# A change to a kernel

A Trainium2 kernel in raw Bass. Each change is traced through the code before it is run; then its result is given, and at the end why.

## The inputs

The reference program's inputs, by name, type and shape:

~~~text
L0_attn_x: float32 [16, 512, 256]
L0_attn_Wr: float32 [256, 256]
L0_attn_Wk: float32 [256, 256]
L0_attn_Wv: float32 [256, 256]
L0_attn_Wo: float32 [256, 256]
L0_attn_W1: float32 [1024, 256]
L0_attn_b1: float32 [1024]
L0_attn_W2: float32 [256, 1024]
L0_attn_b2: float32 [256]
L0_attn_ln1_g: float32 [256]
L0_attn_ln1_b: float32 [256]
L0_attn_ln2_g: float32 [256]
L0_attn_ln2_b: float32 [256]
L0_ffn_We: float32 [8, 256, 256]
L0_ffn_be: float32 [8, 256]
L0_ffn_Wg: float32 [256, 8]
L0_ffn_bg: float32 [8]
~~~

## The kernel

This version passes the check below. Parts that the changes do not touch are left out, as marked.

~~~python
import itertools
from contextlib import ExitStack
import concourse.bass as bass
from concourse import mybir
F32 = mybir.dt.float32
F32R = mybir.dt.float32r
U32 = mybir.dt.uint32
ALU = mybir.AluOpType
ACT = mybir.ActivationFunctionType
P = 128
B, T, D, F, E = 16, 512, 256, 1024, 8
STEPS = 16
N = STEPS * B
CHUNKS = T // STEPS
TILES = N // P
DK = D // P
FK = F // P
RKV_TILES = 3 * DK
EPS = 1e-5
# ... lines 20 to 29 left out
LAG_Y = 1
LAG_S = 3
LAG_Z = 5
LAG_M = 6
LAG_F = 7
LIF_BEATS = CHUNKS + 4
FIRST_STEADY = LAG_F
LAST_FULL = CHUNKS - 1 + LAG_Y
LAST_BEAT = CHUNKS - 1 + LAG_F
FIRST_TAIL = CHUNKS + LAG_S
C_B1, C_B2, C_G1, C_BE1 = 0, FK, FK + DK, FK + 2 * DK
# ... lines 41 to 50 left out
W2_PIECES = FK * D // PIECE
# ... lines 52 to 57 left out
TERM_SLOTS = E - 2
ROW_HH, ROW_LH, ROW_HL = 0, 32, 64
STACK = ROW_HL + E
STEADY = dict(y=(0, 1, 2, 3, 4), y_low=5, z_sum=5, spikes_h1=(), fin_sum=5,
              gate=(6, 7, 8, 9, 10, 11, 12, 13, 14, 15, 17, 19), add_e0=(18, 22),
              ln1_sum=8, ln1_stats=(9, 9), ln1_aggr=10, ln1_norm=12, x1_low=19,
# ... lines 64 to 83 stand in the diff
        self.k = k
    @property
    def edge(self):
        return self.k < FIRST_STEADY or self.k > LAST_FULL
    @property
    def split_y(self):
        return self.k >= FIRST_STEADY and self.has(LAG_RKV)
    @property
    def late(self):
        return self.k > LAST_FULL
    @property
    def ahead(self):
        return self.late and Beat(self.k - 1).late and self.has(LAG_S)
    @property
    def tail(self):
        return self.k >= FIRST_TAIL
    @property
    def last_m(self):
        return self.k == LAST_BEAT - LAG_F + LAG_M
    @property
    def early(self):
        return self.k < FIRST_STEADY
    @property
    def dve_spikes(self):
        return FK if self.edge else 0
    def value(self, per, lag, add=0):
        return per * (self.k - lag) + add
    def has(self, lag):
        return 0 <= self.k - lag < CHUNKS + (lag == LAG_X)
    def lif(self):
        return 0 <= self.k < LIF_BEATS
    def chunk(self, lag):
        return self.value(1, lag)
    def slot(self, lag, slots):
        return (self.k - lag) % slots
    def fills(self, add=0):
        done = lambda lag: min(max(self.k - lag, 0), CHUNKS)
        return 3 * done(LAG_RKV) + 4 * done(LAG_Y) + done(LAG_S) + add
    def w2_fills(self):
        return self.fills(-4 if Beat(self.k - 1).has(LAG_Y) else 0)
    def loads(self, lag, slots):
        return 16 * ((self.k - lag) // slots + 1)
def some(n):
    return n > 0
def build(nc, x_T, x_tok, w_rkv, w_o, w_1, w_2, w_e0, w_e, consts, out):
    with ExitStack() as ctx:
        def sb(name, shape, dt=F32):
            return ctx.enter_context(nc.sbuf_tensor(name, shape, dt))
        def sem(name):
            return ctx.enter_context(nc.semaphore(name))
# ... lines 134 to 146 left out
        neg_half = sb("neg_half", [P, TILES])
# ... lines 148 to 151 left out
        xa = sb("xa", [P, TILES, D])
# ... lines 153 to 156 left out
        x1n = sb("x1n", [P, TILES, D])
# ... lines 158 to 166 left out
        odd_sum = sb("odd_sum", [P, 2, TILES, D])
        acc = sb("acc", [P, 2, TILES, D])
        res = sb("res", [P, TILES, D])
# ... lines 170 to 179 left out
        stats = [sb(f"stats{i}", [P, TILES, 6]) for i in range(4)]
        mv = [sb(f"mv{i}", [P, TILES, 2]) for i in range(4)]
        veps = [sb(f"veps{i}", [P, TILES]) for i in range(4)]
        shift = [sb(f"shift{i}", [P, TILES]) for i in range(4)]
        rstd = [sb(f"rstd{i}", [P, TILES]) for i in range(4)]
        ps_proj = ctx.enter_context(nc.psum_tensor("ps_proj", [P, 2, 2, N], F32))
        ps_attn = ctx.enter_context(nc.psum_tensor("ps_attn", [P, 2, 256], F32))
        ps_zx = ctx.enter_context(nc.psum_tensor("ps_zx", [P, 2, 256], F32))
        ps_e0 = ctx.enter_context(nc.psum_tensor("ps_e0", [P, TILES, 512], F32))
        ps_e = ctx.enter_context(nc.psum_tensor("ps_e", [P, 2, TILES, D], F32))
        consts_loaded = sem("consts_loaded")
        wrkv_loaded = [sem(f"wrkv_loaded{f}") for f in range(3)]
        wrkv_hi_ready, wrkv_lo_ready = sem("wrkv_hi_ready"), sem("wrkv_lo_ready")
        x_hi_ready, x_lo_ready = sem("x_hi_ready"), sem("x_lo_ready")
        xt_lowered = sem("xt_lowered")
        bias_hi_ready, bias_lo_ready = sem("bias_hi_ready"), sem("bias_lo_ready")
        wo_loaded, wo_hi_ready, wo_lo_ready = sem("wo_loaded"), sem("wo_hi_ready"), sem("wo_lo_ready")
        y_hi_ready, y_lo_ready = sem("y_hi_ready"), sem("y_lo_ready")
        raw_loaded = [sem(f"raw_loaded{i}") for i in range(RAW_SLOTS)]
        split_hi, w1_low_ready, low_written = sem("split_hi"), sem("w1_low_ready"), sem("low_written")
        raw_lowered = [sem(f"raw_lowered{i}") for i in range(RAW_SLOTS)]
        xt_loaded = [sem("xt_loaded0"), sem("xt_loaded1")]
        xa_loaded, xb_loaded = sem("xa_loaded"), sem("xb_loaded")
        out_stored = sem("out_stored")
        vec_set, pool_set = sem("vec_set"), sem("pool_set")
        proj_filled, proj_read = sem("proj_filled"), sem("proj_read")
        lif = sem("lif")
        state_steps = sem("state_steps")
        y_steps, attn_done, ln1_steps = sem("y_steps"), sem("attn_done"), sem("ln1_steps")
        x1n_ready, x1T_done, x1_ready = sem("x1n_ready"), sem("x1T_done"), sem("x1_ready")
        x1_hi_ready, x1_lo_ready = sem("x1_hi_ready"), sem("x1_lo_ready")
        s1_ready = sem("s1_ready")
        z_ready, zT_done, xb_ready = sem("z_ready"), sem("zT_done"), sem("xb_ready")
        ln2_steps, ln3_steps = sem("ln2_steps"), sem("ln3_steps")
        x3T_done, x3_hi_ready, x3_lo_ready = sem("x3T_done"), sem("x3_hi_ready"), sem("x3_lo_ready")
        rstd_ready = [sem(f"rstd_ready{i}") for i in range(4)]
        e0_done, expert_done = sem("e0_done"), sem("expert_done")
        gate_steps, gexp_ready = sem("gate_steps"), sem("gexp_ready")
# ... lines 218 to 223 stand in the diff
        ADDED = 16 * (E // 2 - 1)
        GATES_DONE = 13
        def experts_of(fill):
            if fill == E - 2:
                return (E - 1,), range(TILES)
            first = 1 + 2 * (fill // TILES)
# ... lines 230 to 251 left out
        def bias_bank(k):
            return ps_attn if Beat(k).late else ps_zx
        def expert_bank(b, fill):
            if not b.tail:
                return ps_e[:, (b.slot(LAG_M, 2) * (E - 1) + fill) % 2]
            i = ((E - 1) * (b.k - FIRST_TAIL) + fill) % 4
# ... lines 258 to 264 stand in the diff
        block = ctx.enter_context(nc.Block())
        @block.sync
        def _(sp):
            def load_xt(b):
                if some(b.value(1, LAG_X + 1)):
                    sp.wait_ge(x_lo_ready, b.value(1, LAG_X + 1))
                s = b.slot(LAG_X, 2)
                sp.dma_start(xt[:, s], x_T[b.chunk(LAG_X)]).then_inc(xt_loaded[s], 16)
            def beat(b):
# ... lines 274 to 285 left out
                if b.k == LAG_X:
                    load_xt(Beat(LAG_X + 1))
                    sp.dma_start(cst[:], consts).then_inc(consts_loaded, 16)
                    sp.dma_start(wo[:], w_o).then_inc(wo_loaded, 16)
                if b.has(LAG_Y - 1):
                    if some(b.value(LN1_STEPS, LAG_Y, 1)):
                        sp.wait_ge(ln1_steps, b.value(LN1_STEPS, LAG_Y, 1))
                    sp.dma_start(xa[:], x_tok[b.chunk(LAG_Y - 1)]).then_inc(xa_loaded, 16)
                if b.has(LAG_Z - 1):
                    if some(b.value(LN2_STEPS, LAG_Z, LN2_STEPS)):
# ... lines 296 to 300 left out
        def _(pe):
            def split_product(dst, parts):
                mm, n = None, 3 * len(parts)
                i = 0
                for a_hi, a_lo, b_hi, b_lo in parts:
                    for lhs, rhs in ((a_hi, b_hi), (a_lo, b_hi), (a_hi, b_lo)):
                        mm = pe.matmul(dst, lhs, rhs, start=(i == 0), stop=(i == n - 1))
# ... lines 308 to 313 left out
            def rkv(b, f):
# ... lines 315 to 318 left out
                bank = proj_bank(b, f)
                for e in range(2):
# ... lines 321 to 323 left out
                    mm = split_product(ps_proj[:, bank, e, :],
                                       [(wrkv_hi[:, f, cols(k)], wrkv_lo[:, f, cols(k)], x_hi[:, k, :], x_lo[:, k, :])
                                        for k in range(DK)])
                mm.then_inc(proj_filled, 1)
            def attn(b):
# ... lines 329 to 333 left out
                if not b.split_y:
                    for j in range(TILES):
                        for k in range(DK):
                            mm = pe.matmul(ps_attn[:, j, :], y[:, k * N + j * P:k * N + (j + 1) * P],
                                           wo[:, k, :], start=(k == 0), stop=(k == DK - 1))
                else:
# ... lines 340 to 342 left out
                    for j in range(TILES):
                        def tile(k):
                            return slice(k * N + j * P, k * N + (j + 1) * P)
                        mm = split_product(ps_attn[:, j, :], [(y_hi[:, tile(k)], y_lo[:, tile(k)], wo_hi[:, k, :], wo_lo[:, k, :])
                                                              for k in range(DK)])
                mm.then_inc(attn_done, 1)
            def transpose4(dst, src_tile, done):
                for i in range(2):
                    for j in range(2):
                        mm = pe.transpose(dst[:, i, j * P:(j + 1) * P], src_tile(i, j), ident)
                mm.then_inc(done, 1)
# ... lines 354 to 359 left out
            def w2(b, fill):
                bank = proj_bank(b, fill)
                pe.wait_ge(s1_ready, b.value(FK, LAG_S, FK))
                for e in range(DK):
                    for ft in range(FK):
                        for part, wp in enumerate((w2_hi, w2_lo)):
                            c = ft * D + e * P
                            mm = pe.matmul(ps_proj[:, bank, e, :], wp[:, c:c + P], s1[:, ft, :],
                                           start=(ft == 0 and part == 0), stop=(ft == FK - 1 and part == 1))
                mm.then_inc(proj_filled, 1)
            def w1(b, fill0, groups):
                for f in groups:
                    bank = proj_bank(b, fill0 + f)
# ... lines 373 to 375 left out
                    for e in range(2):
                        for k in range(DK):
                            if f == 0 and e == 0:
                                pe.wait_ge(x1_hi_ready, b.value(DK, LAG_Y, k + 1))
                            for wp in (w1_hi, w1_lo):
                                pe.matmul(ps_proj[:, bank, e, :], wp[:, cols(k, e)], x1_hi[:, k, :],
# ... lines 382 to 384 left out
                        for k in range(DK):
                            if f == 0 and e == 0:
                                pe.wait_ge(x1_lo_ready, b.value(DK, LAG_Y, k + 1))
                            mm = pe.matmul(ps_proj[:, bank, e, :], w1_hi[:, cols(k, e)], x1_lo[:, k, :],
                                           start=False, stop=(k == DK - 1))
                    mm.then_inc(proj_filled, 1)
# ... lines 391 to 393 left out
            def expert0(b):
                pe.wait_ge(x3_lo_ready, b.value(1, LAG_M, 1))
                if some(b.value(2, LAG_M)):
                    pe.wait_ge(e0_added, b.value(2, LAG_M))
                for j in range(TILES):
                    mm = split_product(ps_e0[:, j, 0:D + E],
                                       [(*x3_tile(b, LAG_M, k, j), we0_hi[:, k * (D + E):(k + 1) * (D + E)],
                                         we0_lo[:, k * (D + E):(k + 1) * (D + E)]) for k in range(DK)])
                mm.then_inc(e0_done, 1)
            def expert(b, fill):
                if b.tail and (b.k > FIRST_TAIL or fill > 1):
                    if b.k == FIRST_TAIL and fill < 4:
                        pe.wait_ge(proj_read, b.fills())
                    elif b.last_m and fill == E - 2:
                        pe.wait_ge(last_added, fill - 4 - 1)
                    else:
                        pe.wait_ge(term_ready, b.value(E - 1, LAG_M, fill - 3))
                elif some(b.value(E - 1, LAG_M, fill - 1)):
                    pe.wait_ge(term_ready, b.value(E - 1, LAG_M, fill - 1))
                bank = expert_bank(b, fill)
                experts, tiles = experts_of(fill)
                rows = slice(experts[0] - 1, experts[-1])
                for j in tiles:
# ... lines 417 to 423 stand in the diff
                    pe.wait_ge(fin_steps, b.value(FIN_STEPS, LAG_F, 1))
                for j in range(TILES):
                    mm = pe.transpose(ps_attn[0:STACK, j, 0:P], gate_parts[:, j, :].bitcast(F32), ident)
                mm.then_inc(gateT_done, 1)
            def biases(b):
# ... lines 429 to 433 left out
                for j in range(TILES):
                    mm = pe.matmul(bias_bank(b.k)[:, j, :], gate_T[:, j, :], bias_stack[:], start=True, stop=True)
                mm.then_inc(bias_done, 1)
            def z_T(b):
                pe.wait_ge(z_ready, b.value(2, LAG_Z, 2))
                if Beat(b.k - 1).late:
                    pe.wait_ge(x3_lo_ready, b.value(1, LAG_Z))
                elif b.has(LAG_F):
                    pe.wait_ge(fin_steps, b.value(FIN_STEPS, LAG_F, 1))
# ... lines 443 to 450 left out
            def tail(b):
                for part in (0, 1, 2, 3):
                    expert(b, part)
                if b.last_m:
# ... lines 455 to 470 left out
            def beat(b):
                edge = b.edge
# ... lines 473 to 558 left out
        def _(act):
# ... lines 560 to 563 left out
            def to_lif(b, fill, col, tiles, bias, scale=1.0):
                bank = b.fills(fill) % 2
                dst = U[:, (b.k + 1) % 2, :, :]
                act.wait_ge(proj_filled, b.fills(fill + 1))
                if bias is None:
                    v = dst[:, :, col:col + tiles * B].rearrange("p t (g b) -> p g t b", b=B)
                    copy(v, ps_proj[:, bank, 0:tiles, :].rearrange("p g (t b) -> p g t b", b=B)).then_inc(proj_read, 1)
# ... lines 571 to 576 left out
            def read_x1(b):
# ... lines 578 to 585 left out
                for dst, done in ((x1_hi[:], x1_hi_ready), (x1[:, slot], x1_ready)):
                    for k in range(DK):
                        nc.scalar.activation(dst[:, k, :], ps_attn[:, k, :], ACT.Identity,
                                             bias=cst[:, C_BE1 + k:C_BE1 + k + 1],
                                             scale=cst[:, C_G1 + k:C_G1 + k + 1]).then_inc(done, 1)
            def read_expert(b, fill):
                act.wait_ge(expert_done, b.value(E - 1, LAG_M, fill + 1))
                experts, tiles = experts_of(fill)
                bank = expert_bank(b, fill)
                for e in experts:
                    if e == 1:
                        if some(b.value(FIN_STEPS, LAG_M + 1)):
                            act.wait_ge(fin_steps, b.value(FIN_STEPS, LAG_M + 1))
                    elif some(b.value(ADDED, LAG_M + 1, 16 * (e // 2))):
                        act.wait_ge(odd_added if e % 2 else even_added, b.value(ADDED, LAG_M + 1, 16 * (e // 2)))
                if fill == 0:
                    act.wait_ge(gate_steps, b.value(GATE_STEPS, LAG_M, GATES_DONE))
                for e in experts:
                    for j in tiles:
                        dst = odd_sum[:, b.slot(LAG_M, 2), j, :] if e == 1 else term[:, e - 2, j * D:(j + 1) * D]
                        src = bank[:, e - experts[0] if len(experts) == 2 else j, :]
                        last = nc.scalar.activation(dst, src, ACT.Identity,
                                                    scale=gate[:, b.slot(LAG_M, 2), j, e:e + 1])
                last.then_inc(term_ready, 1)
# ... lines 610 to 617 left out
            def normalised(ln, dst, src):
                for j in range(TILES):
                    last = nc.scalar.activation(dst[:, j, :], src[:, j, :], ACT.Identity,
                                                bias=shift[ln][:, j:j + 1], scale=rstd[ln][:, j:j + 1])
                return last
            def read_x3(b):
                act.wait_ge(x3T_done, b.value(1, LAG_Z, 1))
                if some(b.value(E - 1, LAG_Z + 2, E - 1)):
                    act.wait_ge(expert_done, b.value(E - 1, LAG_Z + 2, E - 1))
# ... lines 627 to 631 left out
            def high_y(b):
                if some(b.value(1, LAG_Y)):
# ... lines 634 to 639 left out
            def norm_x1(b):
                act.wait_ge(ln1_steps, b.value(LN1_STEPS, LAG_Y, LN1_STEPS))
                normalised(0, x1n, x1n).then_inc(x1n_ready, 1)
            def norm_x3(b):
# ... lines 644 to 646 left out
                if some(b.value(1, LAG_Z)):
                    act.wait_ge(x3T_done, b.value(1, LAG_Z))
                normalised(2, x3, w).then_inc(x3_ready, 1)
            def weigh(b):
                act.wait_ge(gate_steps, b.value(GATE_STEPS, LAG_M, 7))
                nc.scalar.activation(gexp[:], gdiff[:], ACT.Exp).then_inc(gexp_ready, 1)
            def turned_gates(b):
                act.wait_ge(gateT_done, b.value(1, LAG_M, 1))
                if some(b.value(1, LAG_M)):
# ... lines 656 to 661 stand in the diff
                act.dma_start(out[b.chunk(LAG_F)], res_of(b)[:]).then_inc(out_stored, 16)
            def tail(b):
                if b.has(LAG_M):
# ... lines 665 to 680 stand in the diff
                    leave(b)
            def beat(b):
                if b.tail:
                    tail(b)
                    return
                if b.k == LAG_M:
# ... lines 687 to 691 left out
                if b.has(LAG_RKV):
                    if b.has(LAG_Y):
                        act.wait_ge(y_steps, b.value(Y_STEPS, LAG_Y, Y_STEPS))
                    for f in range(3):
                        to_lif(b, f, 2 * f * B, 2, None)
                        if b.has(LAG_Y) and b.early and f == (0 if b.k == LAG_Y else 1):
# ... lines 698 to 708 left out
                if b.has(LAG_Y) and not b.early:
                    norm_x1(b)
                if b.has(LAG_Y) and b.early and b.k > LAG_Y:
# ... lines 712 to 733 left out
                if b.has(LAG_Y):
                    if b.has(LAG_S):
                        act.wait_ge(s1_ready, b.value(FK, LAG_S, FK))
# ... lines 737 to 748 left out
                if b.has(LAG_Z) and not b.early:
# ... lines 750 to 752 left out
                if b.has(LAG_M):
                    for part in ((2, 3) if b.early else (3,)):
                        read_expert(b, part)
# ... lines 756 to 762 left out
                if b.has(LAG_Z) and not b.early and not b.late:
# ... lines 764 to 775 left out
                    low_x(b)
                if b.has(LAG_M):
                    for part in (4, 5, 6):
                        read_expert(b, part)
                        if part == 4 and b.has(LAG_Z) and b.late:
                            read_x3(b)
# ... lines 782 to 788 stand in the diff
            def spikes_view(slot, tile, tiles):
                return U[:, slot, :, tile * B:(tile + tiles) * B]
            def lif_part(b, c0, c1):
                s = b.k % 2
                done = lif
                before = b.value(2 * STEPS, 0)
                def membrane(t):
                    if some(before + 2 * t):
                        dve.wait_ge(done, before + 2 * t)
                    v.scalar_tensor_tensor(out=U[:, s, t, c0:c1], in0=V[:, c0:c1], scalar=0.5,
                                           in1=U[:, s, t, c0:c1], op0=ALU.mult, op1=ALU.add).then_inc(done, 1)
                def reset(t):
                    dve.wait_ge(done, before + 2 * t + 1)
                    u = U[:, s, t, c0:c1]
                    v.scalar_tensor_tensor(out=V[:, c0:c1], in0=u, scalar=THRESHOLD, in1=u,
                                           op0=ALU.is_lt, op1=ALU.mult).then_inc(done, 1)
# ... lines 805 to 807 left out
            def z_sum(b, k):
                if k == 0:
                    if some(b.value(1, LAG_Z)):
# ... lines 811 to 813 left out
                v.scalar_tensor_tensor(out=z[:, k, :].rearrange("p (t b) -> p t b", b=B), in0=s2,
                                       scalar=THRESHOLD,
                                       in1=x1[:, b.slot(LAG_Z, 4), k, :].rearrange("p (t b) -> p t b", b=B),
                                       op0=ALU.is_ge, op1=ALU.add).then_inc(z_ready, 1)
            def state_step(b, n):
                batch, part = divmod(n, 2 + BATCH)
                steps = slice(BATCH * batch, BATCH * (batch + 1))
                if some(b.value(STATE_STEPS, 0, n)):
# ... lines 822 to 846 left out
            def y_stage(b, step):
# ... lines 848 to 853 left out
                for k in range(DK):
                    v.scalar_tensor_tensor(out=y[:, k * N:(k + 1) * N].rearrange("p (t b) -> p t b", b=B),
                                           in0=spikes_view((b.k - 1) % 2, k, 1), scalar=THRESHOLD,
                                           in1=h[:, :, k * B:(k + 1) * B],
                                           op0=ALU.is_ge, op1=ALU.mult).then_inc(y_steps, 1)
            def bn_stats(ln, j, src, steps):
                v.bn_stats(stats[ln][:, j, :], src).then_inc(steps, 1)
            def bn_aggr(b, ln, steps, per, lag, done):
                after(steps, per, lag, b, done)
                for j in range(TILES):
                    v.bn_aggr(mv[ln][:, j, :], stats[ln][:, j, :]).then_inc(steps, 1)
            def mean_shift(b, ln, steps, lag):
                dve.wait_ge(rstd_ready[ln], b.value(2, lag, 2))
                v.scalar_tensor_tensor(out=shift[ln][:], in0=mv[ln][:, :, 0], scalar=-1.0, in1=rstd[ln][:],
                                       op0=ALU.mult, op1=ALU.mult).then_inc(steps, 1)
            def ln1_sum(b):
# ... lines 870 to 873 left out
                v.tensor_tensor(x1n[:], xa[:], ps_attn[:], ALU.add).then_inc(ln1_steps, 1)
            def ln2_scale(b, j):
                if j == 0 and some(b.value(1, LAG_Z)):
                    dve.wait_ge(x3_ready, b.value(1, LAG_Z))
                v.scalar_tensor_tensor(out=w[:, j, :], in0=ps_zx[:, j, :], scalar=mv[1][:, j, 0:1],
                                       in1=ln2_gain, op0=ALU.subtract, op1=ALU.mult).then_inc(ln2_steps, 1)
            def ln2_add(b, j):
                v.scalar_tensor_tensor(out=w[:, j, :], in0=w[:, j, :], scalar=rstd[1][:, j:j + 1],
                                       in1=xb[:, j, :], op0=ALU.mult, op1=ALU.add).then_inc(ln2_steps, 1)
            def x1_low(b):
# ... lines 884 to 889 left out
            def x3_low(b):
                dve.wait_ge(x3_hi_ready, b.value(1, LAG_Z, 1))
                s = b.slot(LAG_Z, 2)
                if some(b.value(E - 1, LAG_Z + 2, E - 1)):
                    dve.wait_ge(expert_done, b.value(E - 1, LAG_Z + 2, E - 1))
                v.tensor_tensor(x3_lo[:, s], ps_zx[:], x3_hi[:, s].bitcast(F32),
                                ALU.subtract).then_inc(x3_lo_ready, 1)
            def gate_stage(b, step):
                gslot = b.slot(LAG_M, 2)
                chain = lambda n: after(gate_steps, GATE_STEPS, LAG_M, b, n)
# ... lines 900 to 923 left out
                if step == 5:
                    dve.wait_ge(gexp_ready, b.value(1, LAG_M, 1))
                    v.tensor_scalar(gden[:], gexp[:], -1.0, -1.0, ALU.mult, ALU.add).then_inc(gate_steps, 1)
                if step == 6:
                    chain(9)
                    v.reciprocal(gweight[:, :, 0], gden[:]).then_inc(gate_steps, 1)
                if step == 7:
                    chain(10)
                    v.tensor_tensor(gweight[:, :, 1], gexp[:], gweight[:, :, 0], ALU.mult).then_inc(gate_steps, 1)
                if step == 8:
                    chain(11)
                    both = lambda tile: tile[:].rearrange("p j k -> p (j k)").unsqueeze(2).to_broadcast([P, 2 * TILES, E])
                    chosen_rows = chosen[:].rearrange("p j k e -> p (j k) e")
                    v.tensor_tensor(chosen_rows, chosen_rows, both(gweight), ALU.mult).then_inc(gate_steps, 1)
                if step == 9:
                    chain(12)
                    if some(b.value(E - 1, LAG_M + 2, E - 1)):
                        dve.wait_ge(term_ready, b.value(E - 1, LAG_M + 2, E - 1))
                    v.tensor_tensor(gate[:, gslot], chosen[:, :, 0, :], chosen[:, :, 1, :],
                                    ALU.add).then_inc(gate_steps, 1)
                if step == 10:
                    chain(GATES_DONE)
                    if some(b.value(1, LAG_M)):
# ... lines 947 to 950 left out
                if step == 11:
                    chain(GATES_DONE + 1)
                    v.tensor_tensor(gate_parts[:, :, ROW_LH:ROW_LH + E], gate[:, gslot],
                                    gate_parts[:, :, 0:E].bitcast(F32), ALU.subtract).then_inc(gate_steps, 1)
            def add_e0(b, j):
                if j == 0:
                    dve.wait_ge(gate_steps, b.value(GATE_STEPS, LAG_M, GATES_DONE))
                    if some(b.value(FIN_STEPS, LAG_M + 1)):
                        dve.wait_ge(fin_steps, b.value(FIN_STEPS, LAG_M + 1))
                v.scalar_tensor_tensor(out=acc[:, b.slot(LAG_M, 2), j, :], in0=ps_e0[:, j, 0:D],
# ... lines 961 to 979 stand in the diff
                    if n > 0:
                        dve.wait_ge(first_added, fill - 1)
                    op = v.scalar_tensor_tensor(out=total[:, j, :], in0=bank[:, n, :],
                                                scalar=gate[:, b.slot(LAG_M, 2), j, e:e + 1], in1=total[:, j, :],
                                                op0=ALU.mult, op1=ALU.add)
                    if n == 0:
                        op.then_inc(first_added, 1)
                op.then_inc(last_added, 1)
            def fin_stage(b, step):
                chain = lambda n: after(fin_steps, FIN_STEPS, LAG_F, b, n)
                if step == 0:
                    dve.wait_ge(bias_done, b.value(1, LAG_F, 1))
                    dve.wait_ge(term_ready, b.value(E - 1, LAG_F, E - 1))
                    last_term = term[:, E - 3, 0:PIECE].rearrange("p (j d) -> p j d", j=TILES)
                    v.tensor_tensor(last_term, last_term, bias_bank(b.k - 1)[:], ALU.add).then_inc(fin_steps, 1)
# ... lines 995 to 1012 stand in the diff
            def split_w1(b, slot):
                if slot >= 0 and slot % 8 == 5 and slot // 8 < len(pieces_in(b.k - 1)):
                    p = pieces_in(b.k - 1)[slot // 8]
                    if not negated(p):
                        _, hi, lo, n = pieces_of(p)
# ... lines 1018 to 1020 left out
            def x_low_second():
                dve.wait_ge(x_hi_ready, 2)
                v.scalar_tensor_tensor(out=x_lo[:], in0=xt[:, 1], scalar=-1.0, in1=x_hi[:].bitcast(F32),
                                       op0=ALU.mult, op1=ALU.subtract).then_inc(x_lo_ready, 1)
            def bias_low():
                dve.wait_ge(bias_hi_ready, 1)
                rows = slice(ROW_HL, STACK)
                v.scalar_tensor_tensor(out=bias_stack[rows, :], in0=bias_raw[rows, :], scalar=-1.0,
                                   in1=bias_stack[rows, :].bitcast(F32), op0=ALU.mult, op1=ALU.subtract).then_inc(bias_lo_ready, 1)
            def next_sum(b):
                dve.wait_ge(lif, b.value(2 * STEPS, 0, 2 * STEPS))
                z_sum(Beat(b.k + 1), 0)
                z_sum(Beat(b.k + 1), 1)
            def tail(b):
# ... lines 1035 to 1039 left out
                if b.k == FIRST_TAIL:
                    fin_stage(b, 0)
# ... lines 1042 to 1083 left out
                if b.lif():
                    for step in (1, 2, 3):
                        fin_stage(b, step)
                else:
                    fin_stage(b, 4)
            def last_experts(b):
                fin_stage(b, 0)
# ... lines 1091 to 1098 left out
                fin_stage(b, 1)
                fin_stage(b, 2)
                add_expert(b, 4)
                fin_stage(b, 3)
                total = acc[:, b.slot(LAG_M, 2)]
                dve.wait_ge(second_added, 16)
                dve.wait_ge(last_added, 3)
                v.tensor_tensor(total, total, odd_sum[:, b.slot(LAG_M, 2)], ALU.add).then_inc(last_added, 1)
                add_expert(b, 5)
                fin_stage(b, 4)
                dve.wait_ge(bias_done, b.value(1, LAG_M, 1))
                dve.wait_ge(last_added, 5)
                v.tensor_tensor(total, total, bias_bank(b.k)[:], ALU.add).then_inc(last_added, 1)
                add_expert(b, 6)
            def side(b, slot):
                split_w1(b, slot)
                if b.k == 0 and slot == 2:
                    x_low_second()
# ... lines 1117 to 1123 stand in the diff
                        z_sum(b, 1)
                if b.has(LAG_Y):
                    for step in range(5):
                        if slot == at["y"][step]:
                            y_stage(b, step)
                if b.split_y and slot == at["y_low"]:
                    dve.wait_ge(y_hi_ready, b.k - FIRST_STEADY + 1)
                    v.tensor_tensor(y_lo[:], y, y_hi[:].bitcast(F32), ALU.subtract).then_inc(y_lo_ready, 1)
                if b.k == LAG_S and slot == STEPS:
                    dve.wait_ge(wo_hi_ready, 1)
                    v.tensor_tensor(wo_lo[:], wo[:], wo_hi[:].bitcast(F32), ALU.subtract).then_inc(wo_lo_ready, 1)
                if b.has(LAG_S) and b.dve_spikes:
                    for ft in range(FK):
                        if slot == at["spikes_h1"][ft]:
                            spikes_h1(b, ft)
                if b.has(LAG_F) and slot == (at["fin_sum"] if not b.late or Beat(b.k - 1).late else -1):
                    fin_stage(b, 0)
                if b.has(LAG_Z):
                    for j in range(TILES):
                        if slot == at["ln2_stats"][j]:
                            if j == 0:
                                dve.wait_ge(zT_done, b.value(1, LAG_Z, 1))
                            bn_stats(1, j, ps_zx[:, j, :], ln2_steps)
                    if slot == at["ln2_aggr"]:
                        bn_aggr(b, 1, ln2_steps, LN2_STEPS, LAG_Z, 2)
                if b.has(LAG_Y):
                    if slot == at["ln1_sum"]:
                        ln1_sum(b)
                    for j in range(TILES):
                        if slot == at["ln1_stats"][j]:
# ... lines 1154 to 1188 left out
                if b.has(LAG_Z) and slot == at["ln3_shift"]:
                    mean_shift(b, 2, ln3_steps, LAG_Z)
                if b.has(LAG_F):
                    if slot == at["fin_add"]:
                        fin_stage(b, 1)
                    if slot == at["fin_stats"]:
                        fin_stage(b, 2)
                    if slot == at["fin_aggr"]:
                        fin_stage(b, 3)
                if b.has(LAG_Z) and slot == at["x3_low"]:
                    x3_low(b)
                if slot == 2 * STEPS - 1 and Beat(b.k + 1).tail:
                    next_sum(b)
                if b.has(LAG_F) and slot == at["fin_shift"]:
                    fin_stage(b, 4)
            def lif_columns(b):
                has = [0 <= b.k - lag < CHUNKS for lag in (0, 2, 4)]
                edges = [0, COL_H1, COL_H2, COLS]
                return edges[has.index(True)], edges[3 - has[::-1].index(True)]
            def spikes_h1(b, ft):
                if ft == 0 and some(b.w2_fills()):
# ... lines 1210 to 1213 left out
            def beat(b):
                if 0 < b.k <= LIF_BEATS:
                    dve.wait_ge(lif, b.value(2 * STEPS, 0))
                if b.has(LAG_Z) and b.tail:
                    tail(b)
                    return
                if b.last_m:
# ... lines 1221 to 1228 stand in the diff
                    c0, c1 = lif_columns(b)
                    if some(b.fills()):
                        dve.wait_ge(proj_read, b.fills())
                    membrane, reset = lif_part(b, c0, c1)
                    for t in range(STEPS):
                        membrane(t)
# ... lines 1235 to 1244 left out
            v.scalar_tensor_tensor(out=x_lo[:], in0=xt[:, 0], scalar=-1.0, in1=x_hi[:].bitcast(F32),
                                   op0=ALU.mult, op1=ALU.subtract).then_inc(x_lo_ready, 1)
            for f in range(3):
                dve.wait_ge(wrkv_hi_ready, f + 1)
                v.scalar_tensor_tensor(out=wrkv_lo[:, f, :], in0=wrkv_raw[:, f, :], scalar=-1.0,
                                       in1=wrkv_hi[:, f, :].bitcast(F32),
                                       op0=ALU.mult, op1=ALU.subtract).then_inc(wrkv_lo_ready, 1)
# ... lines 1252 to 1254 left out
        def _(pool):
            g = nc.gpsimd
            def reciprocal_std(b, ln, steps, per, lag, done):
                pool.wait_ge(steps, b.value(per, lag, done))
                g.tensor_scalar(veps[ln][:], mv[ln][:, :, 1], EPS, None, ALU.add).then_inc(rstd_ready[ln], 1)
                pool.wait_ge(rstd_ready[ln], b.value(2, lag, 1))
                g.tensor_tensor(rstd[ln][:], veps[ln][:], neg_half[:], ALU.pow).then_inc(rstd_ready[ln], 1)
            def spikes_h1(b, part):
# ... lines 1263 to 1273 left out
            def lower_x(b):
                pool.wait_ge(x_hi_ready, b.value(1, LAG_X, 1))
                g.dma_start(xt[:, b.slot(LAG_X, 2)].rearrange("p k n -> p (k n)"),
                            x_hi[:].bitcast(F32).rearrange("p k n -> p (k n)"),
                            accum_op=ALU.add).then_inc(xt_lowered, 16)
            def lower_weight(p):
                _, hi, _, n = pieces_of(p)
                pool.wait_ge(split_hi, p + 1)
                g.dma_start(term[:, p % RAW_SLOTS, 0:n], hi.bitcast(F32), accum_op=ALU.add).then_inc(raw_lowered[p % RAW_SLOTS], 16)
            def add_even(b, lag, e):
# ... lines 1284 to 1288 left out
                g.dma_start(acc[:, b.slot(lag, 2)].rearrange("p j d -> p (j d)"), term[:, e - 2, 0:PIECE],
                            accum_op=ALU.add).then_inc(even_added, 16)
            def add_odd(b, lag, e):
# ... lines 1292 to 1294 left out
                if e == E - 1:
                    pool.wait_ge(fin_steps, b.value(FIN_STEPS, lag, 1))
                g.dma_start(odd_sum[:, b.slot(lag, 2)].rearrange("p j d -> p (j d)"), term[:, e - 2, 0:PIECE],
                            accum_op=ALU.add).then_inc(odd_added, 16)
            def add_bias(b):
                pool.wait_ge(xb_loaded, b.value(16, LAG_Z, 16))
                g.dma_start(xb[:], x_tok[b.chunk(LAG_Z)], accum_op=ALU.add).then_inc(xb_ready, 16)
            def beat(b):
# ... lines 1303 to 1311 left out
                if has_f:
                    add_even(b, LAG_F, 4)
                    add_odd(b, LAG_F, 5)
                if has_z and not b.late:
                    add_bias(b)
                if has_z and b.early:
# ... lines 1318 to 1322 left out
                if has_f:
                    add_even(b, LAG_F, 6)
                if has_z and not b.early and not b.late:
                    reciprocal_std(b, 1, ln2_steps, LN2_STEPS, LAG_Z, 4)
                if has_f:
                    add_odd(b, LAG_F, 7)
# ... lines 1329 to 1334 left out
                if b.late and Beat(b.k + 1).has(LAG_Z):
                    add_bias(Beat(b.k + 1))
                if has_f:
                    reciprocal_std(b, 3, fin_steps, FIN_STEPS, LAG_F, 6)
                if has_m:
                    add_odd(b, LAG_M, 3)
                if Beat(b.k + 1).tail:
                    add_even(b, LAG_M, 4)
                    add_odd(b, LAG_M, 5)
# ... lines 1344 to 1349 stand in the diff
                    add_even(b, LAG_F, 6)
                    add_odd(b, LAG_F, 7)
                if b.last_m:
                    pool.wait_ge(term_ready, b.value(E - 1, LAG_M, 2))
                    g.dma_start(odd_sum[:, b.slot(LAG_M, 2)].rearrange("p j d -> p (j d)"), term[:, 0, 0:PIECE],
                                accum_op=ALU.add).then_inc(second_added, 16)
                if b.has(LAG_Z):
                    reciprocal_std(b, 2, ln3_steps, LN3_STEPS, LAG_Z, 4)
                    add_even(b, LAG_M, 2)
                    if Beat(b.k + 1).has(LAG_Z):
                        add_bias(Beat(b.k + 1))
                if b.has(LAG_Z):
                    add_odd(b, LAG_M, 3)
                    add_even(b, LAG_M, 4)
                if b.k == FIRST_TAIL:
                    add_odd(b, LAG_M, 5)
                reciprocal_std(b, 3, fin_steps, FIN_STEPS, LAG_F, 6)
                if b.has(LAG_Z) and b.k > FIRST_TAIL:
                    add_odd(b, LAG_M, 5)
            g.memset(neg_half[:], -0.5).then_inc(pool_set, 1)
            pool.wait_ge(pool_set, 1)
            run_beats(beat)
def kernel(**inputs):
    import numpy as np
# ... lines 1374 to 1377 left out
    by_time = x.transpose(1, 0, 2).reshape(CHUNKS, N, D)
# ... lines 1379 to 1385 left out
    consts = np.concatenate([
        col(a["L0_attn_b1"], FK), col(a["L0_attn_b2"], DK), col(a["L0_attn_ln1_g"], DK),
        col(a["L0_attn_ln1_b"], DK), wide(a["L0_ffn_bg"]), wide(a["L0_ffn_bg"]),
        wide(np.arange(E, dtype=np.float32)), np.eye(P, dtype=np.float32),
        wide(a["L0_attn_ln2_g"]), wide(a["L0_attn_ln2_b"]), wide(a["L0_attn_ln2_b"]), bias_rows], axis=1)
    arrays = {
        "x_T": np.concatenate([by_time.transpose(0, 2, 1).reshape(CHUNKS, DK, P, N).transpose(0, 2, 1, 3),
                               np.zeros((1, P, DK, N), np.float32)]),
        "x_tok": by_time.reshape(CHUNKS, TILES, P, D).transpose(0, 2, 1, 3),
# ... lines 1395 to 1397 left out
        "w_2": k_first(a["L0_attn_W2"].T).reshape(P, FK * D),
# ... lines 1399 to 1412 left out
~~~

## The check

Each version is built for the chip and then run in the instruction-level simulator with its race detector on. The run must end, and the outputs must be finite and agree with the reference within bounds. A version can fail by a data race, a semaphore race, a deadlock, NaN or inf, wrong values, a read of memory that it has not written, or a refusal by the build. The simulator fills memory that was never written with NaN and refuses most reads of bytes that still belong to an earlier tile. The race detector takes semaphore waits and drains, with what follows from them, as order. Queue order serves between TensorE's matmuls and transposes, except in the row-tile case below; on another engine it does not order a compute instruction's write after an earlier compute instruction's read, whatever the distance. It also counts as data races, when nothing orders them, two engines on one PSUM bank and 32-partition quadrant, reads included; two matmuls from different row tiles of one tiling mode into one bank and quadrant; and two Pool instructions in which different Q7 cores both read or both write the same 16 partitions, the cores being counted from each operand's start partition. A wait on an engine's compute instruction covers its earlier compute instructions. Most reads of SBUF or PSUM bytes last written under another tensor's name are refused, padding included.

## Change 1, to the kernel above

~~~diff
--- before.py
+++ after.py
@@ -64,20 +64,21 @@
               ln2_stats=(11, 12), ln2_aggr=13, ln2_scale=(16, 17), ln2_add=19,
               ln3_stats=20, ln3_aggr=21, ln3_shift=24, x3_low=30,
               fin_add=24, fin_stats=25, fin_aggr=26, fin_shift=29)
-FILL = dict(z_sum=-1, y=(-1,) * 5, spikes_h1=(0, 1, 2, 3, 3, 5, 6, 8), fin_sum=-1,
+FILL = dict(z_sum=-1, y=(-1,) * 5, spikes_h1=(-1,) * FK, fin_sum=-1,
             gate=(4, 5, 6, 7, 8, 10, 10, 11, 11, 12, 24, 26), add_e0=(13, 14),
-            ln1_sum=4, ln1_stats=(5, 6), ln1_aggr=7, ln1_norm=10, x1_low=17,
+            ln1_sum=1, ln1_stats=(2, 3), ln1_aggr=4, ln1_norm=7, x1_low=17,
             ln2_stats=(0, 0), ln2_aggr=1, ln2_scale=(5, 6), ln2_add=9,
             ln3_stats=10, ln3_aggr=11, ln3_shift=15, x3_low=28,
             fin_add=24, fin_stats=25, fin_aggr=26, fin_shift=31)
+FILL_S = dict(FILL, spikes_h1=(0, 1, 2, 3, 3, 5, 6, 8), ln1_sum=4, ln1_stats=(5, 6), ln1_aggr=7, ln1_norm=10)
 FIRST_Y = dict(FILL, ln1_sum=6, ln1_stats=(7, 8), ln1_aggr=9, ln1_norm=13)
-X1_LOW = {1: 23, 2: 18, 3: 21, 4: 21, 6: 17}
+X1_LOW = {1: 23, 3: 19, 4: 21, 6: 15}
 DRAIN = dict(z_sum=-1, y=(-1,) * 5, spikes_h1=(-1,) * FK, fin_sum=9,
              gate=(-1, -1, -1, -1, 0, 1, 2, 3, 4, 4, 6, 7), add_e0=(11, 12),
              ln1_sum=-1, ln1_stats=(-1, -1), ln1_aggr=-1, ln1_norm=4, x1_low=-1,
              ln2_stats=(0, 1), ln2_aggr=2, ln2_scale=(3, 5), ln2_add=8,
-             ln3_stats=9, ln3_aggr=10, ln3_shift=14, x3_low=23,
-             fin_add=17, fin_stats=18, fin_aggr=19, fin_shift=31)
+             ln3_stats=9, ln3_aggr=10, ln3_shift=16, x3_low=25,
+             fin_add=20, fin_stats=21, fin_aggr=22, fin_shift=31)
 LAST_S = dict(DRAIN, ln3_shift=18, fin_add=22, fin_stats=23, fin_aggr=24, x3_low=26)
 class Beat:
     def __init__(self, k):
@@ -218,6 +219,8 @@
         gateT_done, gateT_ready, bias_done = sem("gateT_done"), sem("gateT_ready"), sem("bias_done")
         e0_added, term_ready = sem("e0_added"), sem("term_ready")
         first_added, last_added, second_added = sem("first_added"), sem("last_added"), sem("second_added")
+        tile_done, tile_steps = [sem(f"tile_done{j}") for j in range(TILES)], [sem(f"tile_steps{j}") for j in range(TILES)]
+        tile_rstd, tile_left = [sem(f"tile_rstd{j}") for j in range(TILES)], [sem(f"tile_left{j}") for j in range(TILES)]
         even_added, odd_added = sem("even_added"), sem("odd_added")
         fin_steps, x3_ready, res_ready = sem("fin_steps"), sem("x3_ready"), sem("res_ready")
         Y_STEPS, LN1_STEPS, LN2_STEPS, LN3_STEPS, GATE_STEPS, FIN_STEPS = 2, 6, 8, 5, 15, 7
@@ -258,7 +261,7 @@
             first = (FIRST_TAIL - LAG_M) * (E - 1) % 2
             return ps_e[:, (first + i) % 2] if i < 2 else ps_proj[:, i - 2]
         def res_of(b):
-            return x1n if b.k == LAST_BEAT else res
+            return x1n if b.k == LAST_BEAT else xa if b.k == FIRST_TAIL else res
         def run_beats(beat):
             for k in range(LAG_X, LAST_BEAT + 1):
                 beat(Beat(k))
@@ -417,7 +420,10 @@
                     dst = bank if len(experts) == 2 else bank[:, j:j + 1, :]
                     mm = split_product(dst, [(*x3_tile(b, LAG_M, k, j), we_hi[:, rows, k * D:(k + 1) * D],
                                               we_lo[:, rows, k * D:(k + 1) * D]) for k in range(DK)])
-                mm.then_inc(expert_done, 1)
+                    if b.last_m and len(experts) == 1:
+                        mm.then_inc(tile_done[j], 1)
+                if len(experts) == 2 or not b.last_m:
+                    mm.then_inc(expert_done, 1)
             def gates_T(b):
                 pe.wait_ge(gate_steps, b.value(GATE_STEPS, LAG_M, GATE_STEPS))
                 if Beat(b.k - 1).late:
@@ -656,6 +662,14 @@
                     act.wait_ge(bias_done, b.value(1, LAG_M))
                 copy(gate_T[:], ps_attn[0:STACK, :, 0:P]).then_inc(gateT_ready, 1)
             def leave(b):
+                if b.k == LAST_BEAT:
+                    for j in range(TILES):
+                        act.wait_ge(tile_steps[j], 4)
+                        nc.scalar.activation(x1n[:, j, :], x1n[:, j, :], ACT.Identity, bias=shift[3][:, j:j + 1],
+                                             scale=rstd[3][:, j:j + 1]).then_inc(tile_left[j], 1)
+                        act.wait_ge(tile_left[j], 1)
+                        act.dma_start(out[b.chunk(LAG_F)][:, j, :], x1n[:, j, :]).then_inc(out_stored, 16)
+                    return
                 act.wait_ge(fin_steps, b.value(FIN_STEPS, LAG_F, FIN_STEPS))
                 normalised(3, res_of(b), res_of(b)).then_inc(res_ready, 1)
                 act.wait_ge(res_ready, b.value(1, LAG_F, 1))
@@ -665,16 +679,17 @@
                     weigh(b)
                     for part in (0, 1):
                         read_expert(b, part)
-                if b.k == FIRST_TAIL + 1:
-                    leave(Beat(FIRST_TAIL))
                 if b.has(LAG_Z):
-                    for part in (2, 3, 4):
+                    for part in (2, 3):
                         read_expert(b, part)
                     norm_x3(b)
                 if b.has(LAG_M):
                     turned_gates(b)
                 if b.has(LAG_Z):
+                    read_expert(b, 4)
                     read_x3(b)
+                    if b.k == FIRST_TAIL + 1:
+                        leave(Beat(FIRST_TAIL))
                     for part in (5, 6):
                         read_expert(b, part)
                 if b.k > FIRST_TAIL:
@@ -782,7 +797,7 @@
                 if b.has(LAG_F):
                     leave(b)
             run_beats(beat)
-            act.wait_ge(out_stored, 16 * CHUNKS)
+            act.wait_ge(out_stored, 16 * (CHUNKS - 1 + TILES))
         @block.vector
         def _(dve):
             v = nc.vector
@@ -961,19 +976,23 @@
                                        scalar=gate[:, b.slot(LAG_M, 2), j, 0:1], in1=x3[:, j, :],
                                        op0=ALU.mult, op1=ALU.add).then_inc(e0_added, 1)
             def add_expert(b, fill):
-                dve.wait_ge(expert_done, b.value(E - 1, LAG_M, fill + 1))
                 experts, tiles = experts_of(fill)
                 bank = expert_bank(b, fill)
                 total = acc[:, b.slot(LAG_M, 2)]
+                if fill < E - 2:
+                    dve.wait_ge(expert_done, b.value(E - 1, LAG_M, fill + 1))
                 if fill == 2:
                     dve.wait_ge(e0_added, b.value(2, LAG_M, 2))
                 else:
                     dve.wait_ge(last_added, {3: 1, 4: 2, 5: 4, 6: 6}[fill])
                 if fill == E - 2:
                     for j in tiles:
+                        dve.wait_ge(tile_done[j], 1)
                         v.scalar_tensor_tensor(out=res_of(Beat(b.k + 1))[:, j, :], in0=bank[:, j, :],
                                                scalar=gate[:, b.slot(LAG_M, 2), j, experts[0]:experts[0] + 1],
-                                               in1=total[:, j, :], op0=ALU.mult, op1=ALU.add).then_inc(fin_steps, 1)
+                                               in1=total[:, j, :], op0=ALU.mult, op1=ALU.add).then_inc(tile_steps[j], 1)
+                        dve.wait_ge(tile_steps[j], 1)
+                        v.bn_stats(stats[3][:, j, :], x1n[:, j, :]).then_inc(tile_steps[j], 1)
                     return
                 j, = tiles
                 for n, e in enumerate(experts):
@@ -995,18 +1014,16 @@
                 if step == 1:
                     dve.wait_ge(even_added, b.value(ADDED, LAG_F, ADDED))
                     dve.wait_ge(odd_added, b.value(ADDED, LAG_F, ADDED))
-                    if some(b.value(16, LAG_F)):
-                        dve.wait_ge(out_stored, b.value(16, LAG_F))
-                    v.tensor_tensor(res[:], acc[:, b.slot(LAG_F, 2)], odd_sum[:, b.slot(LAG_F, 2)],
+                    stored = b.value(16, LAG_F, -16 if b.k in (FIRST_TAIL, FIRST_TAIL + 1) else 0)
+                    if some(stored):
+                        dve.wait_ge(out_stored, stored)
+                    v.tensor_tensor(res_of(b)[:], acc[:, b.slot(LAG_F, 2)], odd_sum[:, b.slot(LAG_F, 2)],
                                     ALU.add).then_inc(fin_steps, 1)
                 if step == 2:
+                    chain(2)
                     for j in range(TILES):
-                        if b.k == LAST_BEAT or j == 0:
-                            chain(2 if b.k < LAST_BEAT else j + 1)
                         bn_stats(3, j, res_of(b)[:, j, :], fin_steps)
                 if step == 3:
-                    if b.k == LAST_BEAT:
-                        dve.wait_ge(res_ready, b.value(1, LAG_F))
                     bn_aggr(b, 3, fin_steps, FIN_STEPS, LAG_F, 4)
                 if step == 4:
                     mean_shift(b, 3, fin_steps, LAG_F)
@@ -1117,7 +1134,7 @@
                 if b.k == LAG_Y + 1 and slot == 2 * STEPS - 1:
                     bias_low()
                 state_in_lif(b, slot)
-                at = STEADY if not b.edge else FIRST_Y if b.k == LAG_Y else FILL if b.early else LAST_S if Beat(b.k + 1).tail else DRAIN
+                at = STEADY if not b.edge else FIRST_Y if b.k == LAG_Y else FILL_S if b.k == LAG_S + 1 else FILL if b.early else LAST_S if Beat(b.k + 1).tail else DRAIN
                 if b.has(LAG_Z):
                     if slot == at["z_sum"]:
                         z_sum(b, 0)
@@ -1221,8 +1238,14 @@
                     last_experts(b)
                     return
                 if b.k == LAST_BEAT:
-                    for step in (2, 3, 4):
-                        fin_stage(b, step)
+                    dve.wait_ge(res_ready, b.value(1, LAG_F))
+                    for j in range(TILES):
+                        dve.wait_ge(tile_steps[j], 2)
+                        v.bn_aggr(mv[3][:, j, :], stats[3][:, j, :]).then_inc(tile_steps[j], 1)
+                    for j in range(TILES):
+                        dve.wait_ge(tile_rstd[j], 2)
+                        v.scalar_tensor_tensor(out=shift[3][:, j:j + 1], in0=mv[3][:, j, 0:1], scalar=-1.0, in1=rstd[3][:, j:j + 1],
+                                               op0=ALU.mult, op1=ALU.mult).then_inc(tile_steps[j], 1)
                     return
                 side(b, -1)
                 if b.lif():
@@ -1344,6 +1367,13 @@
                 for p in lowered_in(b.k + 1):
                     lower_weight(p)
             def tail(b):
+                if b.k == LAST_BEAT:
+                    for j in range(TILES):
+                        pool.wait_ge(tile_steps[j], 3)
+                        g.tensor_scalar(veps[3][:, j:j + 1], mv[3][:, j, 1:2], EPS, None, ALU.add).then_inc(tile_rstd[j], 1)
+                        pool.wait_ge(tile_rstd[j], 1)
+                        g.tensor_tensor(rstd[3][:, j:j + 1], veps[3][:, j:j + 1], neg_half[:, 0:1], ALU.pow).then_inc(tile_rstd[j], 1)
+                    return
                 if b.has(LAG_Z):
                     reciprocal_std(b, 1, ln2_steps, LN2_STEPS, LAG_Z, 4)
                 if b.k < LAST_BEAT:
~~~

### Trace

1. Hunks in order.
 - Schedule tables: FILL, new FILL_S, X1_LOW and DRAIN slot numbers, DVE placement only.
 - New semaphore lists tile_done, tile_steps, tile_rstd, tile_left, TILES each.
 - `res_of`: xa at FIRST_TAIL, x1n at LAST_BEAT, else res.
 - PE `expert`: at last_m with one expert, increments tile_done[j] per tile, not expert_done.
 - ACT `leave`: per-tile path for LAST_BEAT (x1n, shift[3], rstd[3], out).
 - ACT `tail`: leave(Beat(FIRST_TAIL)) and read_expert 4 moved.
 - ACT final wait on out_stored.
 - DVE `add_expert`: fill 6 waits tile_done[j], writes x1n, takes bn_stats into stats[3].
 - `fin_stage` steps 1 to 3: out_stored count, res_of(b), waits removed.
 - `at` picks FILL_S at LAG_S+1.
 - DVE and Pool LAST_BEAT bodies rewritten per tile.

2. Numbers. CHUNKS = 512/16 = 32, N = 256, TILES = 2, D = 256. FIRST_TAIL = 35, LAST_BEAT = 31+7 = 38, last_m is k = 37.

3. Tables. FILL has spikes_h1 all -1, while LIF slots trigger them only with `b.has(LAG_S) and b.dve_spikes`. Early beats are k < 7, and has(LAG_S) begins at k = 3, so k = 3, 5, 6 now run their spikes at slot -1 and k = 4 uses FILL_S. The s2 and h1 spike inputs come from the previous beat's U, and `dve.wait_ge(lif, ...)` at the head of the beat covers that. X1_LOW loses key 2; the line that looks it up is left out, and a default cannot be read here. FILL's own x1_low = 17 suggests one, but that stays unseen.

4. Final count. Chunks 0 to 30 give 31 stores of 16, and the last chunk two, so 33*16 = 528. `16 * (CHUNKS - 1 + TILES)` = 16*33 = 528. It matches.

5. Does anyone still need the dropped seventh expert_done of k = 37 or the FIN_STEPS of k = 38? `add_expert` skips the expert_done wait for fill 6 and waits tile_done instead. Pool's and DVE's k = 38 bodies return before any fin_steps use, and `leave` at 38 returns before its fin_steps wait. Closed for the printed waits.

6. The last fill, PE side. At k = 37, fill 6, `experts_of(6)` returns `(E - 1,), range(TILES)`, so experts = (7,), tiles = 0, 1. `expert_bank`: i = (7*(37-35)+6) % 4 = 20 % 4 = 0, and i < 2 gives `ps_e[:, (first + i) % 2]` with first = (35-6)*7 % 2 = 1, hence ps_e[:, 1]. ps_e is [P, 2, TILES, D] F32, so one such index is 2*256*4 = 2048 bytes per partition. The earlier PSUM tensors take 4096, 2048, 2048 and 4096 bytes, and ps_e 4096, in all 16384: this index is exactly one 2 KiB bank. For j = 0 the destination is `bank[:, 0:1, :]`, and for j = 1 `bank[:, 1:2, :]`: two halves of the same bank, all four quadrants.

7. The DVE side of the same fill. PE runs six matmuls for j = 0, the last with `mm.then_inc(tile_done[0], 1)`, then goes straight into six matmuls for j = 1; the printed loop has no wait between. DVE runs `dve.wait_ge(tile_done[0], 1)` and then `scalar_tensor_tensor(... in0=bank[:, 0, :] ...)`. Is that read ordered against PE's tile 1 writes? The wait orders it after tile 0 only; tile 1 signals tile_done[1], which DVE waits on later. Nothing makes PE wait for DVE either: its only waits in `expert` come before the loop (last_added 6-4-1 = 1).

8. Different columns do not help: the Trainium skill, in its PSUM page, states that a TensorE write and a VectorE read on one bank and 32-partition quadrant at once collide even at disjoint columns. Before the change, DVE waited expert_done for the whole fill, so the second tile's matmuls were covered. Could `dve.wait_ge(last_added, 6)` rescue it? last_added is incremented by DVE itself and says nothing about PE's tile 1. The two accesses stay unordered.

9. DVE's x1n chain. The write increments tile_steps[j] to 1, `dve.wait_ge(tile_steps[j], 1)` then bn_stats to 2, bn_aggr to 3, Pool waits 3, tile_rstd to 2, shift write to 4, ACT waits 4. Each producer is waited on, and the per-tile DMA follows `tile_left[j]`. Pool's operands are SBUF only. Reuse of mv[3], shift[3], rstd[3] at 38 is guarded by `dve.wait_ge(res_ready, b.value(1, LAG_F))` = 31.

10. The moved leave(35). At k = 36 step 1 now waits 16*29-16 = 448 instead of 464, so it covers chunk 27's store but not chunk 28's. res itself is safe, since chunk 28 sits in xa. The dropped store, however, also ordered ACT's reads of shift[3] and rstd[3] in leave(35) before Pool's `reciprocal_std(b, 3, ...)` at k = 36 rewrites rstd[3]. Pool's printed waits before that point reach ACT parts 0 to 3 or fin_steps; leave(35) comes later on ACT, after read_x3. A second possible unordered pair, though part of the DVE tail (1042-1083) is left out and might order it.

11. xa at k = 35. Its last load is chunk 31 at k = 31 and its last printed reader is ln1_sum on DVE at k = 32; later DVE semaphore waits, such as lif at the head of each beat, cover that read before the write.

12. Weighing. The bank collision in steps 6 to 8 lies wholly in printed lines and holds on every schedule for a detector that goes by order. The rstd[3] pair is of the same class and occurs earlier, but depends on unseen lines. No cycle of waits showed up, and no count failed. The forecast is a data race, with the PE write and DVE read on one ps_e bank as the firm case.

Verdict before the run: it fails with a data race (chance of passing: 4 in 100).

### Result

The version failed with a data race.

~~~text
RaceCondition: Single-core race (core 0)
WRITE(rstd3) without proper synchronization with prior op READ(rstd3) which is Activation instruction #1402, but this WRITE is only synchronized with Activation instructions through #1395.
Prior Instruction I-10933 : ACT Activation wait:S[fin_steps]>=203 out=[dt.float32@xa_set:[[512, 128], [1, 256]]] in=[dt.float32@xa_set:[[512, 128], [1, 256]], dt.float32@shift3_set:[[2, 128], [1, 1]], dt.float32@rstd3_set:[[2, 128], [1, 1]], 0] func=ActivationFunctionType.Identity 
Current Instruction I-19922 :  PL TensorTensor wait:S[rstd_ready3]>=59 out=[dt.float32@rstd3_set:[[2, 128], [1, 2]]] in=[dt.float32@veps3_set:[[2, 128], [1, 2]], dt.float32@neg_half_set:[[2, 128], [1, 2]]] op=AluOpType.pow  update:S[rstd_ready3]++1
~~~

## Trying a fix

Step 10 found it: fin_steps>=203 is leave(35) on ACT, rstd_ready3>=59 is Pool's pow at k = 36. Pool must wait for res_ready 29. Steps 6 to 8 name another unordered pair; tile 1 gets the other ps_e bank, after last_added 2.

~~~diff
--- before.py
+++ after.py
@@ -418,4 +418,7 @@
                 rows = slice(experts[0] - 1, experts[-1])
                 for j in tiles:
+                    if b.last_m and len(experts) == 1:
+                        pe.wait_ge(last_added, fill - 4 - 1 + j)
+                        bank = expert_bank(b, fill + j)
                     dst = bank if len(experts) == 2 else bank[:, j:j + 1, :]
                     mm = split_product(dst, [(*x3_tile(b, LAG_M, k, j), we_hi[:, rows, k * D:(k + 1) * D],
@@ -989,5 +992,5 @@
                     for j in tiles:
                         dve.wait_ge(tile_done[j], 1)
-                        v.scalar_tensor_tensor(out=res_of(Beat(b.k + 1))[:, j, :], in0=bank[:, j, :],
+                        v.scalar_tensor_tensor(out=res_of(Beat(b.k + 1))[:, j, :], in0=expert_bank(b, fill + j)[:, j, :],
                                                scalar=gate[:, b.slot(LAG_M, 2), j, experts[0]:experts[0] + 1],
                                                in1=total[:, j, :], op0=ALU.mult, op1=ALU.add).then_inc(tile_steps[j], 1)
@@ -1394,4 +1397,5 @@
                 if b.k == FIRST_TAIL:
                     add_odd(b, LAG_M, 5)
+                pool.wait_ge(res_ready, b.value(1, LAG_F))
                 reciprocal_std(b, 3, fin_steps, FIN_STEPS, LAG_F, 6)
                 if b.has(LAG_Z) and b.k > FIRST_TAIL:
~~~

Pool's wait for 28, 29 and 30 puts each rewrite of rstd[3], and through rstd_ready that of shift[3], after the previous leave. Tile 1 moves to ps_e[:, 0], free once fill 3 is added. No printed wait closes a cycle. The risk is left-out DVE order: the 448 wait on out_stored at k = 36 may race with chunk 28's store. A pass is likelier than not. Chance of passing: 77 in 100.

The patched version failed with a semaphore race.

~~~text
SemaphoreRace: Activation (I-10938) increments semaphore 135:out_stored from 448 to 464 and is not ordered after DVE (I-18293)'s wait for it >= 448, which can be met by Activation (I-10846) (incremented it to 448) and also by this update: on hardware the wait may pass after either.
~~~

### A second try, on top of the first

The rstd3 report is gone, and another fault that it hid now shows; whether the bank repair holds is not yet seen. ACT's I-10846 is chunk 27's store, 28 * 16 = 448; I-10938 is chunk 28's, from leave(35). DVE's I-18293 is the wait in fin_stage(36, 1), lowered by the -16 from 464 to 448. leave(35) waits fin_steps 203, which follows only the 432 wait of k = 35, so chunk 28's increments can fill in for chunk 27's. They must come after the counted ones: ACT waits for 448 before that store. Restoring 464 would undo the change and could close a cycle through read_x3. At k = 35 and 37, fin_steps already orders the next store after DVE's wait.

~~~diff
--- before.py
+++ after.py
@@ -677,4 +677,6 @@
                 normalised(3, res_of(b), res_of(b)).then_inc(res_ready, 1)
                 act.wait_ge(res_ready, b.value(1, LAG_F, 1))
+                if b.k == FIRST_TAIL:
+                    act.wait_ge(out_stored, b.value(16, LAG_F))
                 act.dma_start(out[b.chunk(LAG_F)], res_of(b)[:]).then_inc(out_stored, 16)
             def tail(b):
~~~

ACT now issues chunk 28's store only after all 448 increments of chunks 0 to 27 have landed, so DVE's wait can be met by those alone. Those stores were issued earlier on ACT and depend on nothing later, so no cycle arises. The total of 528 stands. What may remain is a fault at k = 37 or 38 that the stop hid, in left-out order; a pass is likely. Chance of passing: 85 in 100.

The patched version passed the check.

The pass confirms that the Pool wait and the ACT wait close the two reported races; the bank split passed with them but was not tested alone, and nothing was run on a chip. The cost: chunk 28's store waits for chunk 27's. "At k = 35 and 37, fin_steps already orders" holds only for 37: at 35, chunk 27's store follows k = 34's 432 wait, hence the counted increments.

## Why change 1 failed

The deciding rule is the check's: a write on another engine needs a wait behind the earlier read. In the passing kernel the 464 wait gave it to Pool through fin_steps.

The second rule: an increment that a wait did not count, and that can fill in for one it counted, must follow that wait or the increments it counted.

A chip is exposed too: the Trainium skill's architecture overview calls unsynchronised access to the same memory a real hazard. Chunk 28 could be scaled with chunk 29's rstd (not run).

The trace in hindsight. The firm case, the ps_e bank, is not what the first message reports; step 10 held the real pair, ranked as possible. Its 448, 464 and buffers recount correctly. Step 10's "so it covers chunk 27's store" and "res itself is safe", and step 12's "no count failed", do not follow from the count, and the first try's run refused them: the Trainium skill's DMA page says a later DMA's engine increments can fill such a count.

Step 10 leaned on left-out add waits and DVE tail lines; the results settle that they give no order for either pair. The bank fault of steps 6 to 8 is not settled, and no run reported it. DVE waits for `bias_done` in `last_experts` before `add_expert(b, 6)`; if PE issues `biases` after fill 6, which the left-out lines 455 to 470 decide, that wait covers tile 1's matmuls. So step 8's "The two accesses stay unordered", step 12's "lies wholly in printed lines and holds on every schedule" and the first try's "another unordered pair" do not follow from the printed code. The patched version avoids that fault either way: tile 1 uses `expert_bank(b, fill + j)`, i = 21 % 4 = 1, ps_e[:, 0], after last_added reaches 2.

To carry over. When a change loosens a store wait because the output buffer changed, list every other operand that wait protected, such as the per-chunk scale and shift, and find what now orders their next write. Then ask which later stores can fill the lowered count.
